# A change to a kernel

A Trainium2 kernel in raw Bass. Each change is traced through the code before it is run; then its result is given, and at the end why.

## The inputs

From the reference program:

~~~python
kernel_name = 'mk_gnn_preln_d4_gnn_r32_9dc3d6'
~~~

The reference program's inputs, by name, type and shape:

~~~text
x: float32 [3125, 128]
src: int32 [50000]
dst: int32 [50000]
edge_attr_256: float32 [50000, 256]
edge_weight: float32 [50000]
edge_weight1: float32 [50000, 1]
L0_gnn_W1: float32 [128, 128]
L0_gnn_Wt1: float32 [1, 128]
L0_gnn_a_src1: float32 [1, 8, 16]
L0_gnn_a_trg1: float32 [1, 8, 16]
L0_gnn_a_tp1: float32 [1, 8, 16]
L0_gnn_b1: float32 [128]
L0_gnn_Wskip1: float32 [128, 128]
L0_gnn_W2: float32 [128, 128]
L0_gnn_Wt2: float32 [1, 128]
L0_gnn_a_src2: float32 [1, 1, 128]
L0_gnn_a_trg2: float32 [1, 1, 128]
L0_gnn_a_tp2: float32 [1, 1, 128]
L0_gnn_b2: float32 [128]
L1_gnn_Ws: float32 [3, 128, 128]
L1_gnn_bs: float32 [3, 128]
L1_gnn_bn_gamma: float32 [512]
L1_gnn_bn_beta: float32 [512]
L1_gnn_Wout: float32 [512, 128]
L1_gnn_bout: float32 [128]
L2_gnn_W: float32 [256, 128]
L2_gnn_b: float32 [128]
L3_gnn_W_mix: float32 [128, 128]
L3_gnn_log_scale: float32 []
L3_gnn_filter_w: float32 []
L3_gnn_filter_b: float32 []
~~~

## The kernel

This version passes the check below. Parts that the changes do not touch are left out, as marked.

~~~python
import concourse.bass as bass
from concourse import mybir
from contextlib import ExitStack
dt = mybir.dt
F32, I32, BF16 = dt.float32, dt.int32, dt.bfloat16
ALU = mybir.AluOpType
ACT = mybir.ActivationFunctionType
AX = mybir.AxisListType
P = 128
N, E, F = 3125, 50000, 128
NT = -(-N // P)
NP = NT * P
LAST = N - (NT - 1) * P
G = 4
GS = G * P
U = 8
NG = -(-((E + NT * (P - 1)) // P) // (G * U)) * U
T = NG * G
TR = [(t, min(P, T - t)) for t in range(0, T, P)]
SLOTS = T * P
# ... lines 21 to 54 left out
    def sb(self, name, shape, d=F32):
        return self.ctx.enter_context(self.nc.sbuf_tensor(f"{self.name}_{name}", shape, d))
# ... lines 57 to 64 left out
def constants(nc, C):
    with Phase(nc, "cst") as ph:
# ... lines 67 to 69 left out
        def _(pool):
# ... lines 71 to 79 left out
            link(nc.gpsimd.affine_select(out=C.before[:], in_=C.ones[:], compare_op=ALU.is_ge, fill=0.0,
# ... lines 81 to 83 left out
            link(nc.gpsimd.tensor_copy(C.before16[:], C.before[:]))
# ... lines 85 to 87 left out
def attr_group(C, n):
    return C.attr["DS"[n // NG]].rearrange("(n p g) f -> n p g f", p=P, g=G)[n % NG]
class AttrFetch:
    def __init__(self, nc, C, ph, a, kind, first):
        self.nc, self.C, self.kind, self.first = nc, C, kind, first
# ... lines 93 to 96 left out
    def gather(self, pool, k):
        n = self.first + k
        side, slot, turn = "DS"[n // NG], k % HOLD[self.kind], k // HOLD[self.kind]
        if turn:
            pool.wait_ge(self.put[slot], 16 * turn)
        for q in range(G):
            t = n % NG * G + q
# ... lines 104 to 125 left out
class Sorter:
    def __init__(self, nc, ph, C, side, ncol, rec, ntile, count, rec_dram):
        self.nc, self.C, self.ncol = nc, C, ncol
        self.rec, self.ntile, self.count, self.rec_dram = rec, ntile, count, rec_dram
        def sb(name, shape, d=F32):
            return ph.sb(name + side, shape, d)
# ... lines 132 to 143 left out
        self.nta = sb("nta", [P, T])
# ... lines 145 to 148 left out
        self.p_w = [ph.ps(f"p_w{side}{q}", [P, 512]) for q in range(2)]
# ... lines 150 to 183 left out
    def rank(self, V, dve):
# ... lines 185 to 187 left out
        for b in range(NT):
# ... lines 189 to 191 left out
            nc.vector.tensor_tensor(self.tmp[:], self.cum[:, 0:n], self.p_w[b % 2][:, 0:n], ALU.add).then_inc(self.taken, 1)
# ... lines 193 to 209 left out
        V.stt(self.slot[:], self.slot[:], float(T), self.tmp[:], ALU.mult, ALU.add)
# ... lines 211 to 221 left out
                dve.wait_ge(self.counted, i - 1)
            nc.vector.tensor_tensor(self.low[:, i % 2, 0:k, :], self.C.iota_row[:].unsqueeze(1).to_broadcast([P, k, P]),
                                    self.locf[:, i * CB:i * CB + k].unsqueeze(2).to_broadcast([P, k, P]),
                                    ALU.is_equal).then_inc(self.low_ready, 1)
        dve.wait_ge(self.counted, self.blocks)
        V.link(nc.vector.tensor_copy(self.count[:], self.p_cnt[:]))
    def prefixes(self, pe):
        nc, n = self.nc, self.ncol
        for b in range(NT):
            pe.wait_ge(self.oh_made, b + 1)
            if b >= 2:
                pe.wait_ge(self.taken, b - 1)
            nc.tensor.matmul(self.p_w[b % 2][:, 0:n], self.C.before16[:], self.ohb[:, b, :], start=True, stop=True)
            nc.tensor.matmul(self.p_t[b % 2][:, 0:n], self.C.ones16[:], self.ohb[:, b, :], start=True, stop=True).then_inc(self.ranked, 1)
    def count_nodes(self, pe):
        nc = self.nc
        for i in range(self.blocks):
            pe.wait_ge(self.low_ready, i + 1)
            for k in range(min(CB, self.ncol - i * CB)):
                c = i * CB + k
                last = nc.tensor.matmul(self.p_cnt[:], self.low[:, i % 2, k, :], self.ohb[:, :, c],
                                        start=(c == 0), stop=(c == self.ncol - 1))
            last.then_inc(self.counted, 1)
def sort_by_target(nc, C, a, rec, ntile, count, rec_dram):
    with Phase(nc, "sortD") as ph:
        j = Sorter(nc, ph, C, "D", CC, rec, ntile, count, rec_dram)
        keyi = ph.sb("keyi", [P, CC], I32)
        otheri = ph.sb("otheri", [P, CC], I32)
        w1f = ph.sb("w1f", [P, CC])
# ... lines 251 to 257 stand in the diff
        @block.sync
        def _(sp):
            sp.wait_ge(filled, 1)
            for to, frm in ((keyi, a["dst"]), (otheri, a["src"]), (w1f, a["edge_weight1"]), (wf, a["edge_weight"])):
                sp.dma_start(to[:, 0:EC], frm[0:EC * P].rearrange("(p c) -> p c", p=P)).then_inc(loaded, 16)
                sp.dma_start(to[0:ER, EC:EC + 1], frm[EC * P:E].unsqueeze(1)).then_inc(loaded, 16)
            j.pads_out(sp)
            sp.wait_ge(blanked, 1)
            for s in range(KEPT_STRIPS):
                sp.dma_start(C.pairs[s * STRIP:(s + 1) * STRIP, :].rearrange("(p i) n -> p (i n)", p=P),
                             blank[:]).then_inc(C.pairs_cleared, 16)
            j.records_in(sp)
            sp.wait_ge(tr_done, 1)
            for k, (t, n) in enumerate(TR):
                sp.dma_start(C.loc["D"][t:t + n, :], loct[0:n, k, :]).then_inc(loc_stored, 16)
            sp.wait_ge(loc_stored, 16 * len(TR))
        @block.gpsimd
        def _(pool):
            nc.gpsimd.iota(C.tile_iota[:], [[1, T]], base=0, channel_multiplier=0,
                           allow_small_or_imprecise_dtypes=True).then_inc(j.r_ready, 1)
            pool.wait_ge(filled, 1)
            nc.gpsimd.iota(j.r[:, 0:EC, 4].bitcast(I32), [[2, EC]], base=0,
                           channel_multiplier=2 * EC).then_inc(j.r_ready, 1)
            nc.gpsimd.iota(j.r[:, EC:EC + 1, 4].bitcast(I32), [[0, 1]], base=2 * EC * P,
                           channel_multiplier=2).then_inc(j.r_ready, 1)
            pool.wait_ge(loaded, 8 * 16)
            nc.gpsimd.tensor_copy(j.r[:, :, 0].bitcast(I32), otheri[:]).then_inc(j.r_ready, 1)
            nc.gpsimd.tensor_copy(j.r[:, :, 2], w1f[:]).then_inc(j.r_ready, 1)
            nc.gpsimd.tensor_copy(j.r[:, :, 3], wf[:]).then_inc(j.r_ready, 1)
            j.scatter(pool, 6)
        @block.vector
        def _(dve):
# ... lines 290 to 307 left out
            for k, (t, n) in enumerate(TR):
                last = nc.vector.tensor_copy(loct[0:n, k, :], p_tr[0:n, k, :])
            last.then_inc(tr_done, 1)
        @block.tensor
        def _(pe):
# ... lines 313 to 315 left out
            for k, (t, n) in enumerate(TR):
                last = nc.tensor.transpose(p_tr[0:n, k, :], j.rec[:, t:t + n, 1], C.ident[:])
            last.then_inc(tr_ready, 1)
def sort_by_source(nc, C, rec, ntile, count, rec_dram):
    with Phase(nc, "sortS") as ph:
        j = Sorter(nc, ph, C, "S", T, rec, ntile, count, rec_dram)
# ... lines 322 to 332 left out
        def _(dve):
            V = Vector(nc, dve, j.chain)
            j.start_pads(V)
            V.link(nc.vector.memset(j.r[:], 0.0))
            V.link(nc.vector.tensor_single_scalar(j.sloti[:], recd[:, :, 0].bitcast(I32), 7, ALU.logical_shift_right))
            V.link(nc.vector.tensor_single_scalar(j.part[:], recd[:, :, 0].bitcast(I32), P - 1, ALU.bitwise_and))
            V.link(nc.vector.tensor_copy(j.bucketf[:], j.sloti[:]))
            V.link(nc.vector.tensor_copy(j.locf[:], j.part[:]))
            V.ts(j.tmp[:], recd[:, :, 1], 0.0, ALU.is_lt, float(2 * NT), ALU.mult)
            V.tt(j.bucketf[:], j.bucketf[:], j.tmp[:], ALU.add)
            V.link(nc.vector.tensor_copy(j.r[:, :, 1], j.part[:]))
            V.link(nc.vector.tensor_copy(j.tmp[:], C.nt["D"][:]))
            V.stt(j.tmp[:], j.tmp[:], float(P), recd[:, :, 1], ALU.mult, ALU.add)
            V.ts(j.tmp[:], j.tmp[:], 0.0, ALU.max)
            V.link(nc.vector.tensor_copy(j.r[:, :, 0].bitcast(I32), j.tmp[:]))
            V.link(nc.vector.tensor_copy(j.tmp[:], recd[:, :, 4].bitcast(I32)))
            V.ts(j.tmp[:], j.tmp[:], 1.0, ALU.add)
            nc.vector.tensor_copy(j.r[:, :, 4].bitcast(I32), j.tmp[:]).then_inc(j.r_ready, 1)
            j.rank(V, dve)
            j.match_low(V, dve)
        @block.tensor
        def _(pe):
            j.prefixes(pe)
            j.count_nodes(pe)
def list_items(nc, C, rec, key_src, key_dst, key_keep, places):
    with Phase(nc, "items") as top:
        loc_t = top.sb("loc_t", [P, 4, P], BF16)
        dl_t = top.sb("dl_t", [P, 4, P], BF16)
        dt_t = top.sb("dt_t", [P, 4, P], BF16)
# ... lines 362 to 368 stand in the diff
            loc = ph.sb("loc", [P, T])
            ntf = ph.sb("ntf", [P, T])
            real = ph.sb("real", [P, T])
            di = ph.sb("di", [P, 2, T], I32)
            p_tr = [ph.ps(f"p_tr{q}", [P, 4, P]) for q in range(4)]
            chain, prepared, turned, taken, loc_stored = (
                ph.sem(x) for x in ("chain", "prepared", "turned", "taken", "loc_stored"))
            block = ph.block()
            @block.sync
            def _(sp):
                sp.wait_ge(taken, 1)
                for k, (t, m) in enumerate(TR):
                    sp.dma_start(C.loc["S"][t:t + m, :], loct[0:m, k, :]).then_inc(loc_stored, 16)
                sp.wait_ge(loc_stored, 16 * len(TR))
            @block.vector
            def _(dve):
                V = Vector(nc, dve, chain)
                V.link(nc.vector.tensor_copy(C.index["S"], rec[:, :, 4].bitcast(I32)))
                V.link(nc.vector.tensor_single_scalar(di[:, 0], rec[:, :, 0].bitcast(I32), 7, ALU.logical_shift_right))
                V.link(nc.vector.tensor_single_scalar(di[:, 1], rec[:, :, 0].bitcast(I32), P - 1, ALU.bitwise_and))
                V.link(nc.vector.tensor_copy(dtf[:], di[:, 0]))
                V.link(nc.vector.tensor_copy(dlf[:], di[:, 1]))
                V.ts(real[:], rec[:, :, 1], 0.0, ALU.is_ge)
                V.stt(dtf[:], dtf[:], 1.0, real[:], ALU.add, ALU.mult)
                V.stt(dlf[:], dlf[:], 1.0, real[:], ALU.add, ALU.mult)
                V.ts(loc[:], rec[:, :, 1], 1.0, ALU.add)
                V.link(nc.vector.tensor_copy(ntf[:], C.nt["S"][:]))
                for s in (loc_t, dl_t, dt_t, nt_t):
                    V.link(nc.vector.memset(s[:], 0.0))
# ... lines 398 to 400 left out
                for k, (t, m) in enumerate(TR):
                    V.ts(loct[0:m, k, :], p_tr[0][0:m, k, :], -1.0, ALU.add)
# ... lines 403 to 410 left out
            def _(pe):
                pe.wait_ge(prepared, 1)
                for q, s in enumerate((loc, dlf, dtf, ntf)):
                    for k, (t, m) in enumerate(TR):
                        last = nc.tensor.transpose(p_tr[q][0:m, k, :], s[:, t:t + m], C.ident[:])
                last.then_inc(turned, 1)
        with Phase(nc, "itemsb") as ph:
# ... lines 418 to 538 left out
            def _(pe):
                nc.tensor.matmul(p_s[:, 0:4], C.before[:], n[:], start=True, stop=True)
# ... lines 541 to 559 left out
def count_pairs(nc, C, a, key_src, key_dst, key_keep, places):
    OH, KB = 4, 8
    with Phase(nc, "pairs") as ph:
# ... lines 563 to 639 left out
        def _(act):
            act.wait_ge(opened, 1)
            for g in range(NG_ITEMS):
                for h in range(LANES // 2):
# ... lines 644 to 647 left out
                    nc.scalar.copy(blk[:, g % KB, 2 * h:2 * h + 2, :],
                                   p_b[g % 2][:, 2 * h:2 * h + 2, :]).then_inc(kept[h], 1)
def behind(i, u, d):
    return (i + (u + d) // U if (u + d) // U else i), (u + d) % U
def nth(i, u, per=1):
    return i * (U * per) + (u + 1) * per
def tiles(i, u):
    return bass.ds(i * (U * G) + u * G, G)
def gather_groups(nc, pool, ring, indexed, table, rows, gathered, used):
    def issue(i, u):
        wait_apart(pool, indexed, nth(i, u))
# ... lines 659 to 663 left out
    with pool.Fori(1, NG // U) as i:
        for u in range(U):
            wait_apart(pool, used, nth(i - 1, u))
            issue(i, u)
def index_ring(nc, act, rows, ring, indexed):
    def index(i, u):
        nc.scalar.copy(ring[:, u, :], rows[:, tiles(i, u)]).then_inc(indexed, 1)
    return index
def load_key_rows(sp, loc, rowb, loaded, used):
    def issue(i, u):
        keys = loc[tiles(i, u), :].rearrange("t p -> (t p)").partition_broadcast(P)
        sp.dma_start(rowb[:, u, :], keys).then_inc(loaded[u], 16)
    for u in range(U):
        issue(0, u)
    with sp.Fori(1, NG // U) as i:
        for u in range(U):
            sp.wait_ge(used, nth(i - 1, u))
# ... lines 681 to 690 left out
def turns(eng, step):
    for u in range(U):
        step(0, u, before=u)
    with eng.Fori(1, NG // U - 1) as i:
        for u in range(U):
            step(i, u)
    for u in range(U):
        step(NG // U - 1, u, left=U - 1 - u)
# ... lines 699 to 702 left out
def sum_pass(nc, C, name, side, table, acc, squares=False, weights=None):
    W = 2 * F if squares else F
    with Phase(nc, name) as ph:
# ... lines 706 to 709 left out
        indexed, oh_ready, raw_ready, acc_done, acc_set, squared = (
            ph.sem(x) for x in ("indexed", "oh_ready", "raw_ready", "acc_done", "acc_set", "squared"))
# ... lines 712 to 714 left out
        def _(pool):
            gather_groups(nc, pool, ring, indexed, table, lambda u, k: g[:, u, k, 0:F], gathered, acc_done)
        @block.scalar
        def _(act):
            index = index_ring(nc, act, C.rec[side][:, :, 0].bitcast(I32), ring, indexed)
            def step(i, u, before=U, left=U):
                act.wait_ge(gathered[u], i * (16 * G) + 16 * G)
                if squares:
                    nc.scalar.activation(g[:, u, :, F:W], g[:, u, :, 0:F], ACT.Square).then_inc(squared, 1)
            for u in range(U):
                index(0, u)
            with act.Fori(0, NG // U - 1) as i:
                for u in range(U):
                    step(i, u)
                    index(i + 1, u)
            if squares:
                for u in range(U):
                    step(NG // U - 1, u)
        @block.vector
        def _(dve):
            nc.vector.memset(acc[:], 0.0).then_inc(acc_set, 1)
            def build(i, u):
                if weights is None:
                    one_hot(nc, C, side, oh[:, u], i, u).then_inc(oh_ready, 1)
                    return
                one_hot(nc, C, side, oh[:, u], i, u).then_inc(raw_ready, 1)
                dve.wait_ge(raw_ready, nth(i, u))
                w = weights[:, tiles(i, u)].unsqueeze(2).to_broadcast([P, G, P])
                nc.vector.tensor_tensor(oh[:, u], oh[:, u], w, ALU.mult).then_inc(oh_ready, 1)
            def step(i, u, before=U, left=U):
                if left:
                    build(*behind(i, u, 1))
                nt = node_tiles(dve, C, side, i, u)
                dve.wait_ge(acc_done, nth(i, u))
                for s in range(G):
                    dve.wait_ge(acc_set, nth(i, u, G) - G + 1 + s)
                    here = acc[:, bass.ds(nt[s], 1), :].squeeze(1)
                    nc.vector.tensor_tensor(here, here, ps[u][:, s, 0:W], ALU.add).then_inc(acc_set, 1)
            build(0, 0)
            turns(dve, step)
        @block.tensor
        def _(pe):
            with pe.Fori(0, NG // U) as i:
                for u in range(U):
                    pe.wait_ge(oh_ready, nth(i, u))
                    pe.wait_ge(gathered[u], i * (16 * G) + 16 * G)
                    if squares:
                        pe.wait_ge(squared, nth(i, u))
                    tile_sums(nc, lambda k: ps[u][:, k, 0:W], oh[:, u], g[:, u]).then_inc(acc_done, 1)
def gat_pass(nc, C, name, table, H, strg3, stp, acc, negm):
    W, D = F + H, F // H
    with Phase(nc, name) as ph:
        g = ph.sb("g", [P, U, G, W])
# ... lines 768 to 774 stand in the diff
        rrun = ph.sb("rrun", [P, 1])
        m1 = ph.sb("m1", [1, 1])
        nm = ph.sb("nm", [P, U])
        f = ph.sb("f", [P, U])
        ps = [ph.ps(f"ps{u % 2}", [P, G, 256]) for u in range(2)] * (U // 2)
        p_st = ph.ps("p_st", [P, 512])
        p_t = ph.ps("p_t", [P, P])
        p_m = ph.ps("p_m", [P, 1])
        names = ("indexed oht_ready oh_ready chain strg_done max_ready turned m1_ready spread negm_ready ex_ready "
                 "f_ready msg_ready acc_done acc_set")
        (indexed, oht_ready, oh_ready, chain, strg_done, max_ready, turned, m1_ready, spread, negm_ready, ex_ready,
         f_ready, msg_ready, acc_done, acc_set) = (ph.sem(x) for x in names.split())
        gathered = [ph.sem(f"gathered{u}") for u in range(U)]
        rows_loaded = [ph.sem(f"rows_loaded{u}") for u in range(U)]
        block = ph.block()
        @block.gpsimd
        def _(pool):
            gather_groups(nc, pool, ring, indexed, table, lambda u, k: g[:, u, k, :], gathered, msg_ready)
        @block.sync
        def _(sp):
            load_key_rows(sp, C.loc["D"], rowb, rows_loaded, oht_ready)
        @block.vector
        def _(dve):
            LINKS = 5
            nc.vector.memset(rrun[:], -BIG)
            nc.vector.memset(nm[:], BIG)
            nc.vector.memset(acc[:], 0.0).then_inc(acc_set, 1)
            dve.wait_ge(acc_set, 1)
            def turn_keys(i, u):
                dve.wait_ge(rows_loaded[u], i * 16 + 16)
                nc.vector.tensor_scalar(oht[:, u], rowb[:, u], C.iota_col[:], None, ALU.is_equal).then_inc(oht_ready, 1)
            def score(i, u):
                link = Chain(dve, chain, nth(i, u, LINKS) - LINKS)
                dve.wait_ge(gathered[u], i * (16 * G) + 16 * G)
                dve.wait_ge(strg_done, nth(i, u))
# ... lines 810 to 816 left out
            def greatest(i, u):
                dve.wait_ge(turned, nth(i, u))
                nc.vector.tensor_reduce(m1[:], p_t[0:1, :], AX.X, ALU.max).then_inc(m1_ready, 1)
            def take_greatest(i, u):
                dve.wait_ge(spread, nth(i, u))
                nc.vector.tensor_scalar(nm[:, u:u + 1], p_m[:], -1.0, None, ALU.mult).then_inc(negm_ready, 1)
            def add(i, u, nt, s):
                if s == 0:
                    dve.wait_ge(acc_done, nth(i, u))
                    dve.wait_ge(f_ready, nth(i, u))
                dve.wait_ge(acc_set, nth(i, u, G) - G + 1 + s)
# ... lines 828 to 832 left out
                put.then_inc(acc_set, 1)
            def match_keys(i, u):
                one_hot(nc, C, "D", oh[:, u], i, u).then_inc(oh_ready, 1)
            def step(i, u, before=U, left=U):
                dve.wait_ge(ex_ready, nth(i, u))
                nc.vector.tensor_tensor(msg[:, u, :, 0:F].rearrange("p g (h d) -> p g h d", h=H),
                                        g[:, u, :, 0:F].rearrange("p g (h d) -> p g h d", h=H),
                                        msg[:, u, :, F:W].unsqueeze(3).to_broadcast([P, G, H, D]),
                                        ALU.mult).then_inc(msg_ready, 1)
                if before >= 1:
                    last_group = behind(i, u, -1)
                    nt = node_tiles(dve, C, "D", *last_group)
                    add(*last_group, nt, 0)
                if left >= 1:
                    greatest(*behind(i, u, 1))
                if before >= 1:
                    add(*last_group, nt, 1)
                if left >= 3:
                    turn_keys(*behind(i, u, 3))
                if before >= 1:
                    add(*last_group, nt, 2)
                if left >= 1:
                    match_keys(*behind(i, u, 1))
                if before >= 1:
                    add(*last_group, nt, 3)
                if left >= 1:
                    take_greatest(*behind(i, u, 1))
                if left >= 2:
                    score(*behind(i, u, 2))
# ... lines 862 to 869 left out
            turns(dve, step)
            nt = node_tiles(dve, C, "D", NG // U - 1, U - 1)
            for s in range(G):
                add(NG // U - 1, U - 1, nt, s)
        @block.scalar
        def _(act):
            index = index_ring(nc, act, C.rec["D"][:, :, 0].bitcast(I32), ring, indexed)
            def step(i, u):
                act.wait_ge(negm_ready, nth(i, u))
                nc.scalar.activation(msg[:, u, :, F:W], z[:, u], ACT.Exp, bias=nm[:, u:u + 1]).then_inc(ex_ready, 1)
                nc.scalar.activation(f[:, u:u + 1], nm[:, (u - 1) % U:(u - 1) % U + 1], ACT.Exp, bias=nm[:, u:u + 1],
                                     scale=-1.0).then_inc(f_ready, 1)
                nc.scalar.copy(negm[:, bass.ds(i * U + u, 1)], nm[:, u:u + 1])
            for u in range(U):
                index(0, u)
            with act.Fori(0, NG // U - 1) as i:
                for u in range(U):
                    step(i, u)
                    index(i + 1, u)
            for u in range(U):
                step(NG // U - 1, u)
        @block.tensor
        def _(pe):
            def ahead(i, u):
                nt = node_tiles(pe, C, "D", i, u)
                pe.wait_ge(oht_ready, nth(i, u))
                for k in range(G):
                    last = nc.tensor.matmul(p_st[:, k * 3 * H:(k + 1) * 3 * H], oht[:, u, k * P:(k + 1) * P],
                                            strg3[:, bass.ds(nt[k], 1), :].squeeze(1), start=True, stop=True)
                last.then_inc(strg_done, 1)
            def turn_max(i, u):
                pe.wait_ge(max_ready, nth(i, u))
                nc.tensor.transpose(p_t[0:1, :], rrun[:], C.ident[:]).then_inc(turned, 1)
            def spread_max(i, u):
                pe.wait_ge(m1_ready, nth(i, u))
                nc.tensor.matmul(p_m[:], C.ones[0:1, :], m1[:], start=True, stop=True).then_inc(spread, 1)
            def step(i, u, before=U, left=U):
                if left >= 2:
                    ahead(*behind(i, u, 2))
                if left >= 1:
                    spread_max(*behind(i, u, 1))
                pe.wait_ge(oh_ready, nth(i, u))
                pe.wait_ge(msg_ready, nth(i, u))
                tile_sums(nc, lambda k: ps[u][:, k, 0:W], oh[:, u], msg[:, u]).then_inc(acc_done, 1)
                if left >= 2:
                    turn_max(*behind(i, u, 2))
            ahead(0, 0)
            turn_max(0, 0)
            spread_max(0, 0)
            ahead(0, 1)
            turn_max(0, 1)
            turns(pe, step)
def attention_pass(nc, C, name, side, ht, acc, run, cont):
    W = F + 1
    SCALE = float(F) ** -0.5
    with Phase(nc, name) as ph:
# ... lines 926 to 936 stand in the diff
        df = ph.sb("df", [P, U, G])
        f = ph.sb("f", [P, U, G])
        ps = [ph.ps(f"ps{u % 2}", [P, G, 256]) for u in range(2)] * (U // 2)
        p_g = [ph.ps(f"p_g{u}", [P, GS]) for u in range(2)]
        p_l = ph.ps("p_l", [P, GS])
        p_w = ph.ps("p_w", [P, G, P])
        names = ("opened chain turned gt_ready hts_ready pen_ready products m_ready f_ready e_ready "
                 "weights_turned wt_ready acc_done acc_set")
        (opened, chain, turned, gt_ready, hts_ready, pen_ready, products, m_ready, f_ready, e_ready,
         weights_turned, wt_ready, acc_done, acc_set) = (ph.sem(x) for x in names.split())
        gathered = [ph.sem(f"gathered{u}") for u in range(U)]
        rows_loaded = [ph.sem(f"rows_loaded{u}") for u in range(U)]
        block = ph.block()
        @block.sync
        def _(sp):
            keys = C.loc[side]
            def load(i, u):
                loc = keys[tiles(i, u), :].rearrange("t p -> (t p)").partition_broadcast(P)
                sp.dma_start(rowb[:, u, :], loc).then_inc(rows_loaded[u], 16)
                rows = C.attr[side].rearrange("(n p g) f -> n p g f", p=P, g=G)[bass.ds(i * U + u, 1)].squeeze(0)
                sp.dma_start(g[:, u, :, 0:F], rows).then_inc(gathered[u], 16)
            for u in range(U):
                load(0, u)
            with sp.Fori(1, NG // U) as i:
                for u in range(U):
                    sp.wait_ge(pen_ready, nth(i - 1, u))
                    sp.wait_ge(acc_done, nth(i - 1, u))
                    load(i, u)
        @block.vector
        def _(dve):
            START, LINKS = 3, 3
            nc.vector.memset(g[:, :, :, F:W], 1.0).then_inc(opened, 1)
            nc.vector.memset(run[:, 0:1], -BIG)
            link = Chain(dve, chain)
            link(nc.vector.memset(cont[:], 0.0))
            link(nc.vector.tensor_tensor(cont[:, 1:T], C.nt[side][:, 1:T], C.nt[side][:, 0:T - 1], ALU.not_equal))
            link(nc.vector.tensor_scalar(cont[:], cont[:], -2.0 * BIG, None, ALU.mult))
            nc.vector.memset(acc[:], 0.0).then_inc(acc_set, 1)
            dve.wait_ge(acc_set, 1)
            def penalty(i, u):
                dve.wait_ge(rows_loaded[u], i * 16 + 16)
                nc.vector.tensor_scalar(pen[:, u % 2], rowb[:, u], C.iota_col[:], -4.0 * BIG, ALU.not_equal,
                                        ALU.mult).then_inc(pen_ready, 1)
            def add(i, u, nt, s):
                if s == 0:
                    dve.wait_ge(acc_done, nth(i, u))
                    dve.wait_ge(f_ready, nth(i, u))
                dve.wait_ge(acc_set, nth(i, u, G) - G + 1 + s)
# ... lines 985 to 993 stand in the diff
                wait_apart(dve, products, nth(i, u))
                for k in range(G):
                    tile = slice(k * P, (k + 1) * P)
                    most = nc.vector.tensor_tensor_reduce(out=low[:, u % 2, tile], in0=p_l[:, tile], in1=pen[:, u % 2, tile],
                                                          scale=1.0, scalar=-BIG, op0=ALU.add, op1=ALU.max,
                                                          accum_out=mt[:, k:k + 1])
                most.then_inc(chain, 1)
                add_last()
                t0 = i * (U * G) + u * G
                dve.wait_ge(chain, done + 1)
                nc.vector.tensor_tensor_scan(run[:, bass.ds(t0 + 1, G)], cont[:, bass.ds(t0, G)], mt[:],
                                             run[:, bass.ds(t0, 1)], ALU.add, ALU.max).then_inc(chain, 1)
                dve.wait_ge(chain, done + 2)
                nc.vector.tensor_tensor(old[:], run[:, bass.ds(t0, G)], cont[:, bass.ds(t0, G)], ALU.add).then_inc(chain, 1)
                nc.vector.tensor_scalar(nmn[:, u], run[:, bass.ds(t0 + 1, G)], -SCALE, None, ALU.mult)
                dve.wait_ge(chain, done + 3)
                nc.vector.tensor_tensor(df[:, u], old[:], run[:, bass.ds(t0 + 1, G)], ALU.subtract).then_inc(m_ready, 1)
            def step(i, u, before=U, left=U):
                adding = before >= 3
                if adding:
                    back = behind(i, u, -3)
                    nt = node_tiles(dve, C, side, *back)
                    add(*back, nt, 0)
                if left >= 1:
                    penalty(*behind(i, u, 1))
                if adding:
                    add(*back, nt, 1)
# ... lines 1021 to 1033 stand in the diff
        @block.scalar
        def _(act):
            def take_rows(i, u):
                act.wait_ge(turned, nth(i, u))
                nc.scalar.copy(gt[:, u % 2], p_g[u % 2][:]).then_inc(gt_ready, 1)
            def take_nodes(i, u):
                nt = node_tiles(act, C, side, i, u)
# ... lines 1041 to 1046 stand in the diff
                    take_rows(*behind(i, u, 1))
                act.wait_ge(m_ready, nth(i, u))
                for k in range(G):
                    tile = slice(k * P, (k + 1) * P)
# ... lines 1051 to 1063 stand in the diff
                pe.wait_ge(gathered[u], i * 16 + 16)
                for k in range(G):
                    last = nc.tensor.transpose(p_g[u % 2][:, k * P:(k + 1) * P], g[:, u, k, 0:F], C.ident[:])
                last.then_inc(turned, 1)
            def turn_weights(i, u):
                pe.wait_ge(e_ready, nth(i, u))
                for k in range(G):
                    last = nc.tensor.transpose(p_w[:, k, :], e[:, u % 2, k * P:(k + 1) * P], C.ident[:])
                last.then_inc(weights_turned, 1)
            def multiply(i, u):
                pe.wait_ge(hts_ready, nth(i, u))
                pe.wait_ge(gt_ready, nth(i, u))
                for k in range(G):
                    tile = slice(k * P, (k + 1) * P)
                    last = nc.tensor.matmul(p_l[:, tile], hts[:, u % 2, k, :], gt[:, u % 2, tile], start=True, stop=True)
                last.then_inc(products, 1)
            def sums(i, u):
                pe.wait_ge(wt_ready, nth(i, u))
                tile_sums(nc, lambda k: ps[u][:, k, 0:W], wt[:, u % 2], g[:, u]).then_inc(acc_done, 1)
            def step(i, u, before=U, left=U):
                if before >= 1:
                    pe.wait_ge(m_ready, nth(*behind(i, u, -1)))
                multiply(i, u)
                if left >= 1:
                    turn_rows(*behind(i, u, 1))
                if before >= 2:
                    sums(*behind(i, u, -2))
                if before >= 1:
                    turn_weights(*behind(i, u, -1))
            pe.wait_ge(opened, 1)
            turn_rows(0, 0)
            turns(pe, step)
            sums(NG // U - 1, U - 2)
            turn_weights(NG // U - 1, U - 1)
            sums(NG // U - 1, U - 1)
def turn_nodes(nc, C, name, h, ht):
    with Phase(nc, name) as ph:
        p_h = [ph.ps(f"p_h{q}", [P, 512]) for q in range(2)]
        turned, taken = ph.sem("turned"), ph.sem("taken")
        block = ph.block()
        @block.tensor
        def _(pe):
            for t in range(NT):
                if t % 4 == 0 and t >= 8:
                    pe.wait_ge(taken, t // 4 - 1)
                nc.tensor.transpose(p_h[t // 4 % 2][:, t % 4 * P:(t % 4 + 1) * P], h[:, t, :], C.ident[:]).then_inc(turned, 1)
        @block.scalar
        def _(act):
            for t in range(0, NT, 4):
                n = min(4, NT - t)
                act.wait_ge(turned, t + n)
                nc.scalar.copy(ht[:, t:t + n, :], p_h[t // 4 % 2][:, 0:n * P].rearrange("p (t n) -> p t n", n=P)).then_inc(taken, 1)
def linear(nc, C, name, parts, M, finish, store=None, beside=None):
    with Phase(nc, name) as ph:
        K = len(parts)
        BATCHES = NT // NB
        xs = ph.sb("xs", [P, K, NB, F])
        xt = ph.sb("xt", [P, K, NB, P])
        p_t = [ph.ps(f"p_t{q}", [P, 8, P]) for q in range(min(K, 2))]
# ... lines 1123 to 1126 left out
        if store is not None:
            @block.sync
            def _(sp):
                rows, table = store
                with sp.Fori(0, BATCHES) as i:
# ... lines 1132 to 1140 left out
        def _(dve):
# ... lines 1142 to 1145 left out
            with dve.Fori(0, BATCHES - 1) as i:
# ... lines 1147 to 1153 left out
        def _(act):
            def take(i):
                for q in range(K):
                    act.wait_ge(turned, i * K + q + 1)
                    nc.scalar.copy(xt[:, q], p_t[q % 2][:, 0:NB, :]).then_inc(xt_ready, 1)
            take(0)
            with act.Fori(1, BATCHES) as i:
# ... lines 1161 to 1163 left out
        def _(pe):
# ... lines 1165 to 1184 left out
            with pe.Fori(1, BATCHES - 1) as i:
# ... lines 1186 to 1246 left out
def gat_layer(nc, C, name, a, W, Wt, asrc, atrg, atp, b, Wskip, H, x, h, table, last_x=None):
    D, WD = F // H, F + H
    with Phase(nc, name) as top:
# ... lines 1250 to 1254 left out
        negm = top.sb("negm", [P, NG])
        stp = top.sb("stp", [P, T, H])
# ... lines 1257 to 1260 left out
        pen = top.sb("pen", [P, T])
        with Phase(nc, name + "a") as ph:
# ... lines 1263 to 1273 left out
            def _(dve):
# ... lines 1275 to 1278 left out
                V.ts(pen[:], C.rec["D"][:, :, 1], 0.0, ALU.is_lt, -BIG, ALU.mult)
                V.tt(stp[:], C.rec["D"][:, :, 2].unsqueeze(2).to_broadcast([P, T, H]),
                     ch[:].unsqueeze(1).to_broadcast([P, T, H]), ALU.mult)
                V.tt(stp[:], stp[:], pen[:].unsqueeze(2).to_broadcast([P, T, H]), ALU.add)
# ... lines 1283 to 1300 left out
        with Phase(nc, name + "c") as ph:
            fac = ph.sb("fac", [P, NT])
            start = ph.sb("start", [P, NG])
            late = ph.sb("late", [P, NT, NG])
# ... lines 1305 to 1309 left out
            def _(act):
                act.wait_ge(asked, 1)
                nc.scalar.activation(fac[:], fac[:], ACT.Exp, bias=negm[:, NG - 1:NG], scale=-1.0).then_inc(given, 1)
# ... lines 1313 to 1315 left out
            def _(dve):
                V = Vector(nc, dve, chain)
                V.link(nc.vector.tensor_copy(start[:], C.nt["D"][:].rearrange("p (j g) -> p j g", g=G)[:, :, 0]))
                V.tt(late[:], start[:].unsqueeze(1).to_broadcast([P, NT, NG]),
                     C.iota_row[:, 0:NT].unsqueeze(2).to_broadcast([P, NT, NG]), ALU.is_gt)
                V.stt(late[:], late[:], BIG, negm[:].unsqueeze(1).to_broadcast([P, NT, NG]), ALU.mult, ALU.add)
# ... lines 1322 to 1368 left out
def target_pass(nc, C, name, hd, hterms, tau, tterms, dinv, bias, strip, extra, strip_in, next_in, extra_in):
    with Phase(nc, name) as ph:
# ... lines 1371 to 1390 left out
        def _(pe):
            pe.wait_ge(extra_in[0], 32)
            with pe.Fori(0, NE // EXTRAS) as i:
# ... lines 1394 to 1413 left out
        def _(dve):
            V = Vector(nc, dve, chain)
            nc.vector.memset(s[:], 0.0).then_inc(extra_taken, 2)
            with dve.Fori(0, NE // EXTRAS) as i:
# ... lines 1418 to 1443 left out
def source_pass(nc, C, name, a, first_attr, gg, tau, tterms, ocnt, old, new, strip, extra, strip_in, extra_in, real):
    GROUPS = 3
    with Phase(nc, name) as ph:
# ... lines 1447 to 1475 left out
        def _(pe):
            pe.wait_ge(extra_in[1], 32)
            with pe.Fori(0, NE // 4) as i:
# ... lines 1479 to 1505 left out
        def _(dve):
# ... lines 1507 to 1511 left out
            with dve.Fori(0, NE // 4) as i:
# ... lines 1513 to 1529 left out
            def step(i):
                V.tt(tau[:, i, :], tau[:, i, :], old[:, i, :], ALU.subtract)
                dve.wait_ge(given, i + 1)
                V.tt(tau[:, i, :], tau[:, i, :], gg[:, i, :], ALU.mult)
                V.tt(new[:, i, :], tau[:, i, :], old[:, i, :], ALU.add)
            for i in range(NT):
# ... lines 1536 to 1544 left out
                if i:
                    step(i - 1)
            step(NT - 1)
# ... lines 1548 to 1688 left out
def attention_layer(nc, C, name, a, x, h):
    with Phase(nc, name) as top:
        accs = {side: top.sb("acc" + side, [P, NT, F + 1]) for side in "DS"}
        run = {side: top.sb("run" + side, [P, T + 1]) for side in "DS"}
        cont = {side: top.sb("cont" + side, [P, T]) for side in "DS"}
# ... lines 1694 to 1700 left out
        with Phase(nc, name + "a") as ph:
            den = ph.sb("den", [P, NT])
            low = ph.sb("low", [P, T])
# ... lines 1704 to 1718 left out
            def _(dve):
                V = Vector(nc, dve, chain)
                for k, side in enumerate("DS"):
                    for b_ in range(NT):
                        V.ts(low[:], C.nt[side][:], float(b_), ALU.not_equal, -4.0 * BIG, ALU.mult)
                        V.link(nc.vector.tensor_tensor_reduce(out=low[:], in0=low[:], in1=run[side][:, 1:T + 1], scale=1.0,
# ... lines 1725 to 1746 left out
def filter_layer(nc, C, name, a, x, h, table):
    with Phase(nc, name) as top:
        agg = top.sb("agg", [P, NT, F])
        wt = top.sb("wt", [P, T])
        w = top.sb("w", [P, F])
        save_table(nc, C, name + "s", h[:], table)
        with Phase(nc, name + "a") as ph:
            sc = ph.sb("sc", [P, 4])
            v = ph.sb("v", [P, 3, T])
            ok = ph.sb("ok", [P, T])
            oki = ph.sb("oki", [P, T], dt.uint32)
# ... lines 1758 to 1774 left out
            def _(dve):
# ... lines 1776 to 1791 left out
                V.link(nc.vector.memset(wt[:], 0.0))
                V.link(nc.vector.copy_predicated(wt[:], oki[:], v[:, 0]))
        sum_pass(nc, C, name + "d", "D", table, agg, weights=wt)
# ... lines 1795 to 1802 left out
                V.link(nc.vector.reciprocal(deg[:], deg[:]))
                V.tt(agg[:], agg[:], per_node(deg[:]), ALU.mult)
                V.tt(x[:], x[:], h[:], ALU.add)
        def finish(i, y):
            at = x[:, bass.ds(i * NB, NB), :]
            return nc.vector.tensor_tensor(at, at, y, ALU.add)
        linear(nc, C, name + "l", [(agg, w[:])], F, finish)
class Shared:
    pass
def program(nc, a, out):
    ctx = ExitStack()
    with ctx:
        def sb(name, shape, d=F32):
            return ctx.enter_context(nc.sbuf_tensor(name, shape, d))
        C = Shared()
        C.iota_row = sb("iota_row", [P, P])
        C.iota_col = sb("iota_col", [P, 1])
        C.ident = sb("ident", [P, P])
        C.ones = sb("ones", [P, P])
        C.before = sb("before", [P, P])
        C.iota16 = sb("iota16", [P, P], BF16)
        C.ones16 = sb("ones16", [P, P], BF16)
        C.before16 = sb("before16", [P, P], BF16)
        C.ext_col = sb("ext_col", [1, NE], I32)
        C.ext_row = sb("ext_row", [1, NE], I32)
        PASSED[:] = [nc.alloc_semaphore("passed")]
        constants(nc, C)
        C.rec, C.nt, C.cnt, C.loc, C.index = {}, {}, {}, {}, {}
        records = {}
# ... lines 1832 to 1838 stand in the diff
        C.index["D"], C.index["S"] = C.rec["D"][:, :, 4].bitcast(I32), index_s[:]
        C.attr = {side: nc.dram_tensor(f"attr{side}", [SLOTS, F], F32).ap() for side in "DS"}
        C.pairs = nc.dram_tensor("pairs", [STRIPS * STRIP, 2 * P], F16).ap()
        with Phase(nc, "graph") as top:
            C.tile_iota = top.sb("tile_iota", [P, T])
            C.pairs_cleared = top.sem("pairs_cleared")
            sort_by_target(nc, C, a, C.rec["D"], C.nt["D"], C.cnt["D"], records["D"])
            rec_s = top.sb("recS", [P, T, RW])
            sort_by_source(nc, C, rec_s, C.nt["S"], C.cnt["S"], records["S"])
            keys = [top.sb(f"key_{k}", [P, NI]) for k in ("src", "dst", "keep")]
            places = top.sb("places", [1, NI], I32)
            list_items(nc, C, rec_s, *keys, places)
            count_pairs(nc, C, a, *keys, places)
        clear_semaphores(nc)
        x = sb("x_now", [P, NT, F])
        h = sb("h_now", [P, NT, F])
        t136 = nc.dram_tensor("table_heads", [NP, F + 8], F32).ap()
        t129 = nc.dram_tensor("table_head", [NP, F + 1], F32).ap()
        table = nc.dram_tensor("table", [NP, F], F32).ap()
        with Phase(nc, "in") as ph:
            loaded, cleared = ph.sem("loaded"), ph.sem("cleared")
            block = ph.block()
            @block.vector
            def _(dve):
                nc.vector.memset(x[:, NT - 1, :], 0.0).then_inc(cleared, 1)
            @block.sync
            def _(sp):
                sp.wait_ge(cleared, 1)
                whole = (NT - 1) * P
# ... lines 1868 to 1896 left out
def kernel(**inputs):
# ... lines 1898 to 1903 left out
    for name, value in inputs.items():
# ... lines 1905 to 1908 left out
        aps[name] = nc.dram_tensor(f"in_{name}", v.shape, _mybir.dt.from_np(v.dtype), kind="ExternalInput").ap()
    out = nc.dram_tensor("out_x", (N, F), F32, kind="ExternalOutput").ap()
# ... lines 1911 to 1913 left out
~~~

## The check

Each version is built for the chip and then run in the instruction-level simulator with its race detector on. The run must end, and the outputs must be finite and agree with the reference within bounds. A version can fail by a data race, a semaphore race, a deadlock, NaN or inf, wrong values, a read of memory that it has not written, or a refusal by the build. The simulator fills memory that was never written with NaN and refuses most reads of bytes that still belong to an earlier tile.

## Change 1, to the kernel above

~~~diff
--- before.py
+++ after.py
@@ -251,7 +251,7 @@
         wf = ph.sb("wf", [P, CC])
         blank = ph.sb("blank", [P, NT * 2 * P], F16)
         p_tr = ph.ps("p_tr", [P, 4, P])
-        loct = ph.sb("loct", [P, len(TR), P])
+        loct = ph.sb("loct", [P, len(TR), P], BF16)
         filled, loaded, blanked, tr_ready, tr_done, loc_stored = (
             ph.sem(x) for x in ("filled", "loaded", "blanked", "tr_ready", "tr_done", "loc_stored"))
         block = ph.block()
@@ -362,7 +362,7 @@
         nt_t = top.sb("nt_t", [P, 4, P], BF16)
         jj = top.sb("jj", [P, 3, 4])
         n = top.sb("n", [P, 4])
-        loct = top.sb("loct", [P, len(TR), P])
+        loct = top.sb("loct", [P, len(TR), P], BF16)
         with Phase(nc, "itemsa") as ph:
             dtf = ph.sb("dtf", [P, T])
             dlf = ph.sb("dlf", [P, T])
@@ -768,7 +768,7 @@
         msg = ph.sb("msg", [P, U, G, W])
         oh = ph.sb("oh", [P, U, G, P])
         oht = ph.sb("oht", [P, U, GS], BF16)
-        rowb = ph.sb("rowb", [P, U, GS])
+        rowb = ph.sb("rowb", [P, U, GS], BF16)
         ring = ph.sb("ring", [P, U, G], I32)
         z = ph.sb("z", [P, U, G, H])
         rm = ph.sb("rm", [P, 1])
@@ -926,11 +926,11 @@
         g = ph.sb("g", [P, U, G, W])
         gt = ph.sb("gt", [P, 2, GS])
         hts = ph.sb("hts", [P, 2, G, P])
-        pen = ph.sb("pen", [P, 2, GS])
+        pen = ph.sb("pen", [P, 2, GS], BF16)
         low = ph.sb("low", [P, 2, GS])
         e = ph.sb("e", [P, 2, GS])
         wt = ph.sb("wt", [P, 2, G, P])
-        rowb = ph.sb("rowb", [P, U, GS])
+        rowb = ph.sb("rowb", [P, U, GS], BF16)
         mt = ph.sb("mt", [P, G])
         old = ph.sb("old", [P, G])
         nmn = ph.sb("nmn", [P, U, G])
@@ -985,9 +985,6 @@
                 here = acc[:, bass.ds(nt[s], 1), :].squeeze(1)
                 nc.vector.scalar_tensor_tensor(here, here, f[:, u, s:s + 1], ps[u][:, s, 0:W], ALU.mult,
                                                ALU.add).then_inc(acc_set, 1)
-            def take_weights(i, u):
-                dve.wait_ge(weights_turned, nth(i, u))
-                nc.vector.tensor_copy(wt[:, u % 2], p_w[:]).then_inc(wt_ready, 1)
             def greatest(i, u, add_last):
                 done = nth(i, u, LINKS) - LINKS + START
                 dve.wait_ge(pen_ready, nth(i, u))
@@ -1021,13 +1018,9 @@
                 greatest(i, u, lambda: add(*back, nt, 2) if adding else None)
                 if adding:
                     add(*back, nt, 3)
-                if before >= 1:
-                    take_weights(*behind(i, u, -1))
             penalty(0, 0)
             turns(dve, step)
             for u in (U - 3, U - 2, U - 1):
-                if u == U - 1:
-                    take_weights(NG // U - 1, U - 1)
                 nt = node_tiles(dve, C, side, NG // U - 1, u)
                 for s in range(G):
                     add(NG // U - 1, u, nt, s)
@@ -1041,6 +1034,11 @@
                 for k in range(G):
                     last = nc.scalar.copy(hts[:, u % 2, k, :], ht[:, bass.ds(nt[k], 1), :].squeeze(1))
                 last.then_inc(hts_ready, 1)
+            def take_weights(i, u, before=U):
+                if before >= 2:
+                    act.wait_ge(acc_done, nth(*behind(i, u, -2)))
+                act.wait_ge(weights_turned, nth(i, u))
+                nc.scalar.copy(wt[:, u % 2], p_w[:]).then_inc(wt_ready, 1)
             def step(i, u, before=U, left=U):
                 if left >= 1:
                     take_nodes(*behind(i, u, 1))
@@ -1051,13 +1049,12 @@
                     ex = nc.scalar.activation(e[:, u % 2, tile], low[:, u % 2, tile], ACT.Exp, bias=nmn[:, u, k:k + 1], scale=SCALE)
                 ex.then_inc(e_ready, 1)
                 nc.scalar.activation(f[:, u], df[:, u], ACT.Exp, scale=SCALE).then_inc(f_ready, 1)
+                if before >= 1:
+                    take_weights(*behind(i, u, -1), before=before - 1)
             take_nodes(0, 0)
             take_rows(0, 0)
-            with act.Fori(0, NG // U - 1) as i:
-                for u in range(U):
-                    step(i, u)
-            for u in range(U):
-                step(NG // U - 1, u, left=U - 1 - u)
+            turns(act, step)
+            take_weights(NG // U - 1, U - 1)
         @block.tensor
         def _(pe):
             def turn_rows(i, u):
@@ -1832,7 +1829,7 @@
         for s in "DS":
             C.nt[s] = sb(f"nt{s}", [P, T], I32)
             C.cnt[s] = sb(f"cnt{s}", [P, NT])
-            C.loc[s] = nc.dram_tensor(f"loc{s}", [T, P], F32).ap()
+            C.loc[s] = nc.dram_tensor(f"loc{s}", [T, P], BF16).ap()
             records[s] = nc.dram_tensor(f"records{s}", [SLOTS, RW], F32).ap()
         C.rec["D"] = sb("recD", [P, T, RW])
         index_s = sb("indexS", [P, T], I32)
~~~

### Trace

1. Diff in order.
 - Sort by target: `loct` becomes BF16.
 - `list_items`: `loct` becomes BF16.
 - `gat_pass`: `rowb` becomes BF16.
 - `attention_pass`: `pen` and `rowb` become BF16.
 - DVE: `take_weights` and its calls in `step` and in the tail are removed.
 - ACT: `take_weights` is added, called at the end of `step` and once after the loop; the loop becomes `turns(act, step)`. Touched: `p_w`, `wt`, `weights_turned`, `acc_done`, `wt_ready`.
 - `C.loc` in DRAM becomes BF16.

2. Does every DMA on the loc path keep one dtype? `C.loc["D"]` and `C.loc["S"]` are stored from the two `loct` tiles, both BF16, and loaded into the two `rowb` tiles, both BF16. The Trainium skill's DMA page says a casting DMA must come from GpSimd; these sync-queue DMAs do not cast. Values are node places within a tile, at most 127, or a negative pad. BF16 holds integers to 256 exactly, so `is_equal` and `not_equal` against `C.iota_col` give the same results. This closes.

3. Does `pen` in BF16 change values? It holds 0 or `-4.0 * BIG`. BF16 has fp32's exponent range and rounds by under 0.4 percent, so a masked entry stays below `scalar=-BIG`, and its exponential stays zero. Both `in1` of the reduce and the output of `tensor_scalar` are in SBUF, where 2-byte elements are legal. The buffers shrink, so space is not at issue.

4. Is the copy on ACT legal, and are its bytes made first? `nc.scalar.copy(wt[:, u % 2], p_w[:])` reads fp32 PSUM and writes fp32 SBUF. `act.wait_ge(weights_turned, nth(i, u))` puts it after the transposes. `turns` gives `before=u` on the first turn: step 1 takes group 0 with before 0, step 2 takes group 1 with before 1, step 3 takes group 2 with before 2 and waits for `acc_done` 1. The tail takes the last group. All groups are taken once.

5. Can `wt` or `p_w` be overwritten early? `wt` for group n lies in slot n%2, last read by `sums(n-2)`; the wait on `acc_done` of n-2 covers it. PE step n runs `sums(n-2)`, which waits for `wt_ready` of n-2, before `turn_weights(n-1)` rewrites `p_w`. Both close.

6. Do the engines wait in a circle? ACT step n ends by waiting for `weights_turned` of n-1, from PE step n. PE step n needs `hts_ready` and `gt_ready` of n (ACT step n-1), `m_ready` of n-1 (DVE step n-1), `wt_ready` of n-2 (ACT step n-1) and `e_ready` of n-1. DVE step n needs `products` of n and `acc_done` of n-3, from PE steps n and n-1. In ACT step n, `take_rows` of n+1 needs `turn_rows(n+1)`, issued in PE step n before `sums`. All edges point backward; no cycle.

7. What did the removed DVE block order? First `low` and `e`. DVE writes `low[:, n%2]` in `greatest(n)`, last read by the exponentials of n-2. `products` of n comes from PE step n, after PE step n-1 passed `e_ready` of n-2 in `turn_weights(n-2)`. `low` is still ordered. `e` of n is written after ACT itself waited for `weights_turned` of n-2 at the end of step n-1. Both survive.

8. Next, `ps`. The list is `[...] * (U // 2)` over two tiles, so group m uses tile m%2, and `sums(m)` overwrites what `add(m-2)` reads. Each tile is 4 x 256 fp32, 4 KiB, two banks; parts s=2 and s=3 lie in the second bank. Which wait puts `sums(m)` after `add(m-2, ..., 3)`?

9. Before the change, with group 2: `sums(2)` is in PE step 4 and waits for `wt_ready` 3. That increment came from DVE step 3, whose order was `add(0,0)`, `penalty(4)`, `add(0,1)`, `greatest(3)` containing `add(0,2)`, `add(0,3)`, then `take_weights(2)`. So the DVE's `wt_ready` stood behind all reads of tile 0.

10. After the change, `wt_ready` 3 comes from ACT step 3: it waits for `m_ready` 4, runs the exponentials, then waits for `acc_done` 1 and `weights_turned` 3. `acc_done` 1 says that PE finished `sums(0)`, not that DVE read it. `weights_turned` 3 is PE's own. `m_ready` 4 is raised in `greatest(3)` by the `df` subtraction, after `add(0,2)` but before `add(0,3)`.

11. Do PE step 4's other waits cover it? It waits for `m_ready` 4 (as above), `hts_ready` 5 and `gt_ready` 5 (both ACT step 3, before its `m_ready` wait), `gathered` of group 5 in `turn_rows(5)`, and `wt_ready` 3. The `gathered` load waits only for DMA and, in later turns, `pen_ready` and `acc_done` of eight groups before. None follows `add(0,3)`. That read itself raises only `acc_set`, which the printed PE body never waits for. `tile_sums` is left out, but its call carries neither group count nor `acc_set`.

12. Middle trip, group m: `sums(m)` in PE step m+2 needs `m_ready` of m+1, raised before `add(m-2, ..., 3)` in DVE step m+1. The same hole opens every group while the loops run. The read `ps[u][:, 3, 0:W]` on DVE and the matmul write of `ps[u][:, 3, 0:W]` on PE are in one bank with no order. The Trainium skill's PSUM page says that a TensorE write and a VectorE access of one bank and quadrant at once collide.

13. Tail: DVE's last adds are for groups U-3 to U-1, and the last `sums` calls lose the same protection: `sums` of the last group overwrites the tile of group U-3, whose adds are in DVE's tail. After the change `wt_ready` of the last group waits only for `acc_done` of U-3. There all four parts are unordered.

14. Weighing: dtypes, slots and waits elsewhere close, and no deadlock appears. The unordered pair on `ps` is in the printed order of every group, even if timing usually lets `add(...,3)` finish first. A detector that goes by ordering should report a data race between DVE's read and PE's next sums in the attention pass.

Verdict before the run: it fails with a data race (chance of passing: 8 in 100).

### Result

The version failed with a data race.

~~~text
PsumBankConflict: PSUM bank conflict (core 0): PE WRITE(attD_ps0) and the earlier DVE READ(attD_ps0) both use PSUM bank 1, partitions 0-31, and nothing orders them: the earlier instruction is DVE instruction #9175 and engine PE is only synchronized with DVE instructions through #9174.
Prior Instruction I-44654 : DVE TensorScalarPtr out=[dt.float32@att_accD_set:R[DVE_tmp_44652][[3225, 128], [1, 129]]] in=[dt.float32@att_accD_set:R[DVE_tmp_44652][[3225, 128], [1, 129]], dt.float32@attD_f_set+3:[[32, 128], [1, 1]], dt.float32@attD_ps0_set+768:[[1024, 128], [1, 129]]] op0=AluOpType.mult reverse0=False op1=AluOpType.add reverse1=False apply_transpose=False is_tensor_scalar_addr=False is_scalar_tensor_tensor=True is_tensor_tensor_scan=False negate_second_output=False  update:S[attD_acc_set]++1
Current Instruction I-47201 :  PE Matmult out=[dt.float32@attD_ps0_set+512:[[1024, 128], [1, 129]]] in=[dt.float32@attD_g_set+1290:[[4128, 128], [1, 129]], dt.float32@attD_wt_set+256:[[1024, 128], [1, 128]]] start_tensor_calc=True stop_tensor_calc=True tile_size=(128, 128) tile_position=(0, 0) 
~~~

## Trying a fix

Steps 8 to 12 found this. The DVE read at `attD_ps0_set+768` is part 3 with `f` at u=0 (#9175); PE's write at +512 is part 2 with `g` offset 1290, u=2. PE is synchronized only through #9174. `sums` needs the `acc_set` count that ends `add` two groups back.

~~~diff
--- before.py
+++ after.py
@@ -1075,5 +1075,7 @@
                     last = nc.tensor.matmul(p_l[:, tile], hts[:, u % 2, k, :], gt[:, u % 2, tile], start=True, stop=True)
                 last.then_inc(products, 1)
-            def sums(i, u):
+            def sums(i, u, before=U):
+                if before >= 2:
+                    pe.wait_ge(acc_set, nth(*behind(i, u, -2), G) + 1)
                 pe.wait_ge(wt_ready, nth(i, u))
                 tile_sums(nc, lambda k: ps[u][:, k, 0:W], wt[:, u % 2], g[:, u]).then_inc(acc_done, 1)
@@ -1085,5 +1087,5 @@
                     turn_rows(*behind(i, u, 1))
                 if before >= 2:
-                    sums(*behind(i, u, -2))
+                    sums(*behind(i, u, -2), before=before - 2)
                 if before >= 1:
                     turn_weights(*behind(i, u, -1))
~~~

The memset gives `acc_set` 1 and each group adds 4, so group 0 ends at 5, the count that `sums` of group 2 awaits. Groups 0 and 1 skip the wait; both tail calls keep it. DVE step m+1 finishes `add` of m-2 without `sums` of m, and its tail adds U-3 before needing the last sums, so no circle appears. A left-out line or another hidden fault is the remaining risk, and a small one. Chance of passing: 90 in 100.

The patched version passed the check.

The run confirms that this wait removes the reported conflict and that nothing else fails the check; the patched version was not run on a chip. It cures the fault and keeps the BF16 buffers and the copy on ACT. It gives up any overlap of `sums` with the last `add` two groups back. The wait also holds back parts 0 and 1, in the other bank, as `wt_ready` did before the change.

## Why change 1 failed

PE's writes to a bank of a PSUM tile that two groups share must be ordered after DVE's reads of that bank, on the same partitions, two groups back. The message names the bank and the missing order.

In the passing kernel the DVE's `take_weights(*behind(i, u, -1))` followed `add(*back, nt, 3)`, so `wt_ready` carried that order. By the Trainium skill's PSUM page the chip does not arbitrate such a collision: if the two overlap, it raises an error and can return wrong data.

The trace in hindsight. Step 10 decided it: `m_ready` 4 comes "after `add(0,2)` but before `add(0,3)`", which leaves a gap of a single instruction. Step 12 names part 3 for the write; the reported write is part 2, in the same bank, as step 8 had already placed it. Steps 8 to 12 hold in what the verdict takes from them. Step 13's "only" is too strong: the last copy also waits for `weights_turned` of its own group and stands behind that group's `m_ready`, but neither follows the tail adds, so its conclusion holds. Its tail gap, all four parts of group U-3, is not the pair that the message reports; the patched version closes it too, since the last `sums` keeps `before=U`. Step 3 rests on the unprinted value of `BIG`, step 2 on unprinted pad values; the patched version keeps the BF16 buffers and passed, which settles both for these inputs. Step 11's open point, the left-out `tile_sums`, is settled by the message. Step 14's "timing usually lets" is a guess.

To carry over. When a copy moves from one engine to another, list what its semaphore increment also ordered by standing behind earlier instructions on the old engine, especially reads of a PSUM tile that is reused two groups later.
